# A change to a kernel

A Trainium2 kernel in raw Bass. Each change is traced through the code before it is run; then its result is given, and at the end why.

## The inputs

From the reference program:

~~~python
kernel_name = 'mk_conv_seq_d1_conv_nhwc512_4b5a4b'
_drawn_inputs = setup_inputs
def setup_inputs(seed: int = 0):
    np.random.seed(seed)
    _w = jnp.asarray
    def _rec_inputs():
        import jax
        import jax.numpy as jnp
        _gk = jax.random.key(seed)
        x = 7.22e-05 + 1 * jax.random.normal(jax.random.fold_in(_gk, 1), (8, 32, 64, 512), jnp.float32)
        return x
    x = _rec_inputs()
    def _L0_conv_setup():
        import jax, jax.numpy as jnp
        import numpy as np
        IN_DIM = 512
        REDUCED = IN_DIM // 8
        B, C, H, W = (8, 32, 64, IN_DIM)
        key = jax.random.key(seed)
        ks = jax.random.split(key, 9)
        s_in = 1.0 / np.sqrt(IN_DIM)
        inp = {'x': jax.random.normal(ks[0], (B, C, H, W), dtype=jnp.float32), 'wq': jax.random.uniform(ks[1], (IN_DIM, REDUCED), jnp.float32, -s_in, s_in), 'bq': jax.random.uniform(ks[2], (REDUCED,), jnp.float32, -s_in, s_in), 'wk': jax.random.uniform(ks[3], (IN_DIM, REDUCED), jnp.float32, -s_in, s_in), 'bk': jax.random.uniform(ks[4], (REDUCED,), jnp.float32, -s_in, s_in), 'wv': jax.random.uniform(ks[5], (IN_DIM, IN_DIM), jnp.float32, -s_in, s_in), 'bv': jax.random.uniform(ks[6], (IN_DIM,), jnp.float32, -s_in, s_in), 'wo': jax.random.uniform(ks[7], (IN_DIM, IN_DIM), jnp.float32, -s_in, s_in), 'bo': jax.random.uniform(ks[8], (IN_DIM,), jnp.float32, -s_in, s_in)}
        return inp
    _L0_conv_all = _L0_conv_setup()
    _L0_conv_in = {k: v for k, v in _L0_conv_all.items() if k in ('wq', 'bq', 'wk', 'bk', 'wv', 'bv', 'wo', 'bo', )}
    del _L0_conv_all
    return {
        "x": x,
        "L0_conv_wq": _L0_conv_in["wq"],
        "L0_conv_bq": _L0_conv_in["bq"],
        "L0_conv_wk": _L0_conv_in["wk"],
        "L0_conv_bk": _L0_conv_in["bk"],
        "L0_conv_wv": _L0_conv_in["wv"],
        "L0_conv_bv": _L0_conv_in["bv"],
        "L0_conv_wo": _L0_conv_in["wo"],
        "L0_conv_bo": _L0_conv_in["bo"],
    }
def setup_inputs(seed=0):
    import zlib
    import numpy as np
    out = dict(_drawn_inputs(seed))
    spreads = {}
    factors = {'L0_conv_bq': 7.045, 'L0_conv_bk': 8.0, 'L0_conv_bv': 3.793}
    for name, (base, spread) in spreads.items():
        noise = np.random.default_rng([zlib.crc32(name.encode()), seed]).standard_normal(out[name].shape)
        drawn = base * np.exp(spread * noise) if base else spread * noise
        out[name] = jnp.asarray(drawn.astype(out[name].dtype))
    for name, factor in factors.items():
        out[name] = (out[name] * factor).astype(out[name].dtype)
    return out
~~~

## The kernel

This version passes the check below. Lines that stand in the diff are not repeated here, as marked.

~~~python
# ... lines 1 to 16 stand in the diff
    NC = N // CH
    TPC = CH // P
# ... lines 19 to 27 stand in the diff
            return ctx.enter_context(nc.sbuf_tensor(name, shape, dt))
        def pb(name):
            return ctx.enter_context(nc.psum_tensor(name, [P, 512], fp32))
# ... lines 31 to 36 stand in the diff
        v_lo = sb("v_lo", [P, NT, D], fp32r)
        k_hl = sb("k_hl", [P, N], fp32r)
        k_one = sb("k_one", [P, N], fp32r)
        q_hh = sb("q_hh", [P, N], fp32r)
        q_lm = sb("q_lm", [P, N], fp32r)
        q_next = sb("q_next", [P, CH], fp32r)
        w_hi = sb("w_hi", [P, KT, D], fp32r)
        w_lo = sb("w_lo", [P, KT, D], fp32r)
        wkq_hi = sb("wkq_hi", [P, KT, P], fp32r)
        wkq_lo = sb("wkq_lo", [P, KT, P], fp32r)
        prob = [sb(f"prob{i}", [P, CH], fp32) for i in range(2)]
        prob_hi = [sb(f"prob_hi{i}", [P, CH], fp32r) for i in range(2)]
        prob_lo = [sb(f"prob_lo{i}", [P, CH], fp32r) for i in range(2)]
        psum_keys = sb("psum_keys", [P, CH], fp32)
        bias_row = sb("bias_row", [P, D], fp32)
        ident = sb("ident", [P, P], fp32)
        ones = sb("ones", [P, P], fp32)
        bkq = sb("bkq", [P, 1], fp32)
        bv_col = sb("bv_col", [P, KT], fp32)
        maxes = sb("maxes", [P, TPC, NC], fp32)
        neg_max = sb("neg_max", [P, TPC], fp32)
# ... lines 58 to 83 stand in the diff
        s_wkq_hi = sem("s_wkq_hi")
# ... lines 85 to 91 stand in the diff
        s_kq_hi = sem("s_kq_hi")
        s_kq_lo = sem("s_kq_lo")
        s_v_ps = sem("s_v_ps")
        s_v_hi = sem("s_v_hi")
        s_v_lo = sem("s_v_lo")
        s_xbias = sem("s_xbias")
        s_max_ps = sem("s_max_ps")
        s_max = sem("s_max")
        s_neg_max = sem("s_neg_max")
        s_row_ps = sem("s_row_ps")
        s_row = sem("s_row")
        s_q_next = sem("s_q_next")
        s_s_ps = sem("s_s_ps")
        s_prob_hi = sem("s_prob_hi")
        s_prob = sem("s_prob")
        s_prob_lo = sem("s_prob_lo")
        s_keysum = sem("s_keysum")
        s_sum_ps = sem("s_sum_ps")
        s_inv = sem("s_inv")
        s_o_ps = sem("s_o_ps")
        s_o_free = sem("s_o_free")
        block = ctx.enter_context(nc.Block())
        def read(ap):
            return ap.bitcast(fp32)
        def chunk(c):
# ... lines 117 to 156 stand in the diff
            nc.gpsimd.memset(ones[:, :], 1.0).then_inc(s_ident, 1)
            pool.wait_ge(s_ident, 2)
            nc.gpsimd.affine_select(out=ident[:, :], in_=ident[:, :], compare_op=ALU.not_equal, fill=1.0,
                                    base=0, pattern=[[-1, P]], channel_multiplier=1).then_inc(s_ident, 1)
            pool.wait_ge(s_bias, 1)
            def sum_keys(b, u, m):
                sums = b * NC * (NT - 1) + u * (NT - 1) + m - 1
                if m > 1:
                    pool.wait_ge(s_keysum, sums)
                pool.wait_ge(s_prob, b * NC * NT + u * NT + m + 1)
                before = prob[0] if m == 1 else psum_keys
                nc.gpsimd.tensor_tensor(psum_keys[:, :], before[:, :], prob[m % 2][:, :],
# ... lines 169 to 175 stand in the diff
                    for m in range(1, NT):
                        sum_keys(b, u, m)
                for m in range(1, NT):
                    sum_keys(b, LAST, m)
        @block.scalar
        def _(act):
            act.wait_ge(s_wkq_in, 64)
            nc.scalar.copy(wkq_hi[:, :, :], wkq_in).then_inc(s_wkq_hi, 1)
# ... lines 184 to 194 stand in the diff
                for dst, src in ((k_hl[0:R, s], 0), (k_one[0:R, s], 0), (q_hh[R:P, s], R), (q_hh[0:R, s], R)):
                    nc.scalar.activation(dst, kq_ps[src:src + R, :], ACT.Identity,
# ... lines 197 to 203 stand in the diff
                nc.scalar.activation(prob_hi[m % 2][:, :], s_ps[m % 2][:, :], ACT.Exp).then_inc(s_prob_hi, 1)
                if m >= 2:
                    act.wait_ge(s_prob_lo, n - 1)
                    act.wait_ge(s_keysum, b * NC * (NT - 1) + u * (NT - 1) + max(m - 2, 1))
                elif m == 0 and not first_unit:
# ... lines 209 to 230 stand in the diff
            dve.wait_ge(s_wkq_hi, 1)
# ... lines 232 to 253 stand in the diff
                    dve.wait_ge(s_kq_hi, b * 4 * NC + 4 * c + 2 * n + 2)
                    nc.vector.scalar_tensor_tensor(out=dst, in0=kq_ps[r:r + R, :], scalar=bkq[r:r + R, :],
                                                   in1=read(hi), op0=ALU.add,
# ... lines 257 to 263 stand in the diff
                    ins.then_inc(s_o_free, 1)
            def part_max(b, u, i):
                n = b * NC * NT + u * NT + i
                dve.wait_ge(s_max_ps, n + 1)
                nc.vector.tensor_reduce(maxes[:, i % TPC, i // TPC:i // TPC + 1], m_ps[i % 2][:, :],
                                        AX.X, ALU.max).then_inc(s_max, 1)
            def whole_max(b, u):
                dve.wait_ge(s_max, b * NC * NT + u * NT + NT)
                nc.vector.tensor_reduce(neg_max[:, :], maxes[:, :, :], AX.X, ALU.max,
                                        negate=True).then_inc(s_neg_max, 1)
            def max_row(b, u):
                dve.wait_ge(s_row_ps, b * NC + u + 1)
                nc.vector.tensor_copy(q_lm[R:R + 1, chunk(u)], row_ps[R:R + 1, :]).then_inc(s_row, 1)
            def prob_low(b, u, m):
                n = b * NC * NT + u * NT + m
                dve.wait_ge(s_prob, n + 1)
                nc.vector.tensor_tensor(prob_lo[m % 2][:, :], prob[m % 2][:, :], read(prob_hi[m % 2][:, :]),
                                        ALU.subtract).then_inc(s_prob_lo, 1)
            def finish(b, u, j):
                dve.wait_ge(s_o_ps, b * NT + u * TPC + j + 1)
# ... lines 284 to 305 stand in the diff
                dve.wait_ge(s_inv, b * NC + u + 1)
                finish(b, u, 0)
                if not last:
# ... lines 309 to 355 stand in the diff
            nc.tensor.matmul(s_ps[0][:, :], ones[0:1, :], bo_row, start=False, stop=True).then_inc(s_bias_ps, 1)
            pe.wait_ge(s_wkq_lo, 1)
# ... lines 358 to 374 stand in the diff
                for k in range(KT):
                    mm = product3(kq_ps[:, :], wkq_hi[:, k, :], wkq_lo[:, k, :], xt_hi[c % 2][:, k, :],
# ... lines 377 to 389 stand in the diff
                if i >= 2:
                    pe.wait_ge(s_max, b * NC * NT + u * NT + i - 1)
                j, c = i % TPC, i // TPC
                nc.tensor.matmul(m_ps[i % 2][:, :], q[:, j * P:(j + 1) * P], k_hl[:, c * CH:(c + 1) * CH],
                                 start=True, stop=True).then_inc(s_max_ps, 1)
            def turn_max(b, u):
                pe.wait_ge(s_neg_max, b * NC + u + 1)
                for j in range(TPC):
                    mm = nc.tensor.matmul(row_ps[:, j * P:(j + 1) * P],
                                          neg_max[:, j:j + 1].to_broadcast([P, P]), ident[:, :],
                                          start=True, stop=True)
                mm.then_inc(s_row_ps, 1)
            def scores(b, u, m, first_unit=False):
                n = b * NC * NT + u * NT + m
                if m >= 2 or (m == 0 and not first_unit):
                    pe.wait_ge(s_prob, n - 1)
                if m == 0:
                    pe.wait_ge(s_row, b * NC + u + 1)
                s = slice(m * P, (m + 1) * P)
                nc.tensor.matmul(s_ps[m % 2][:, :], k_hl[:, s], q_hh[:, chunk(u)], start=True, stop=False)
                nc.tensor.matmul(s_ps[m % 2][:, :], k_one[0:R + 1, s], q_lm[0:R + 1, chunk(u)],
                                 start=False, stop=True).then_inc(s_s_ps, 1)
            def weigh_v(b, u, m):
                n = b * NC * NT + u * NT + m
                first, last = m == 0, m == NT - 1
                hi, lo = prob_hi[m % 2], prob_lo[m % 2]
                pe.wait_ge(s_prob_hi, n + 1)
                if not last:
                    for j in range(TPC):
                        js = slice(j * P, (j + 1) * P)
                        if first:
                            pe.wait_ge(s_o_free, b * FREES + u * TPC + j + 1)
                        nc.tensor.matmul(o_ps[j][:, :], hi[:, js], v_hi[:, m, :], start=first, stop=False)
                        nc.tensor.matmul(o_ps[j][:, :], hi[:, js], v_lo[:, m, :], start=False, stop=False)
                    pe.wait_ge(s_prob_lo, n + 1)
                    for j in range(TPC):
                        nc.tensor.matmul(o_ps[j][:, :], lo[:, j * P:(j + 1) * P], v_hi[:, m, :],
                                         start=False, stop=False)
                    return
                pe.wait_ge(s_prob_lo, n + 1)
                for j in range(TPC):
                    js = slice(j * P, (j + 1) * P)
                    product3(o_ps[j][:, :], hi[:, js], lo[:, js], v_hi[:, m, :], v_lo[:, m, :],
                             False, True).then_inc(s_o_ps, 1)
                    if j == 0:
                        sum_rows(b, u)
            def sum_rows(b, u):
                pe.wait_ge(s_keysum, (b * NC + u + 1) * (NT - 1))
                for j in range(TPC):
                    mm = nc.tensor.matmul(sum_ps[:, j:j + 1], psum_keys[:, j * P:(j + 1) * P], ones[:, 0:1],
                                          start=True, stop=True)
                mm.then_inc(s_sum_ps, 1)
            def unit(b, u, last):
                i = 0
                for m in range(NT):
                    if m < NT - 1:
                        scores(b, u, m + 1)
# ... lines 447 to 453 stand in the diff
                            i += 1
# ... lines 455 to 484 stand in the diff
    from concourse import mybir as _mybir
# ... lines 486 to 496 stand in the diff
~~~

## The check

Each version is built for the chip and then run in the instruction-level simulator with its race detector on. The run must end, and the outputs must be finite and agree with the reference within bounds. A version can fail by a data race, a semaphore race, a deadlock, NaN or inf, wrong values, a read of memory that it has not written, or a refusal by the build. The simulator fills memory that was never written with NaN and refuses most reads of bytes that still belong to an earlier tile.

## Change 1, to the kernel above

~~~diff
--- before.py
+++ after.py
@@ -1,16 +1,15 @@
 import concourse.bass as bass
 from concourse import mybir
 from contextlib import ExitStack
-def attention_block(nc, x, wq, bq, wk, bk, wv, bv, wo, bo, out):
+def attention_block(nc, x, xT, wkq, bkq_dram, wvT, bv, wo, bo, out):
     fp32 = mybir.dt.float32
     fp32r = mybir.dt.float32r
     ALU = mybir.AluOpType
     ACT = mybir.ActivationFunctionType
     AX = mybir.AxisListType
     P = 128
-    B, H1, H2, D = x.shape
-    N = H1 * H2
-    R = wq.shape[1]
+    B, N, D = x.shape
+    R = wkq.shape[1] // 2
     KT = D // P
     NT = N // P
     CH = 512
@@ -19,9 +18,10 @@
     LAST = NC - 1
     FREES = TPC + NT
     assert 2 * R == P and NC * CH == N and KT * P == D and D == CH
-    x_v = x.rearrange("b h w d -> b (h w) d").rearrange("b (c t p) d -> b c p t d", c=NC, p=P)
-    out_v = out.rearrange("b h w d -> b (h w) d").rearrange("b (c t p) d -> b c p t d", c=NC, p=P)
-    MAX_AT = [2 if m in (1, 3, 5, 7) else 1 for m in range(12)] + [0] * (NT - 12)
+    x_v = x.rearrange("b (c p t) d -> b c p t d", c=NC, p=P)
+    out_v = out.rearrange("b (c p t) d -> b c p t d", c=NC, p=P)
+    MAX_AT = [2 if 2 <= m < 8 else 1 if 8 <= m < 12 else 0 for m in range(NT)]
+    X_AT = 4
     ROW_AT = 14
     with ExitStack() as ctx:
         def sb(name, shape, dt):
@@ -31,6 +31,7 @@
         def sem(name):
             return ctx.enter_context(nc.semaphore(name))
         xnat = sb("xnat", [P, NT, D], fp32)
+        xt_in = sb("xt_in", [P, KT, CH], fp32)
         xt_hi = [sb(f"xt_hi{i}", [P, KT, CH], fp32r) for i in range(2)]
         xt_lo = [sb(f"xt_lo{i}", [P, KT, CH], fp32r) for i in range(2)]
         v_hi = sb("v_hi", [P, NT, D], fp32r)
@@ -58,26 +59,23 @@
         inv_sum = sb("inv_sum", [P, TPC], fp32)
         wkq_in = prob[0][:, :].rearrange("p (t n) -> p t n", t=KT)
         bo_row = psum_keys[0:1, :]
-        wv_in = xnat[:, 4:8, :]
+        wvT_in = xnat[:, 4:8, :]
         wo_in = xnat[:, 8:12, :]
-        wvT = xnat[:, 12:16, :]
         o_ps = [pb(f"o_ps{i}") for i in range(TPC)]
         s_ps = [pb(f"s_ps{i}") for i in range(2)]
         m_ps = [pb(f"m_ps{i}") for i in range(2)]
-        t_ps = o_ps[0:2]
-        v_ps = o_ps[2:4]
+        v_ps = o_ps
         kq_ps = s_ps[1]
         row_ps = m_ps[0]
         sum_ps = m_ps[1]
-        s_wv_in = sem("s_wv_in")
-        s_wo_in = sem("s_wo_in")
+        s_w_in = sem("s_w_in")
+        s_b_in = sem("s_b_in")
         s_wkq_in = sem("s_wkq_in")
+        s_xt_in = sem("s_xt_in")
         s_x_in = [sem(f"s_x_in{c}") for c in range(NC)]
         s_stored = [sem(f"s_stored{c}") for c in range(NC)]
         s_ident = sem("s_ident")
         s_const = sem("s_const")
-        s_wvT_ps = sem("s_wvT_ps")
-        s_wvT = sem("s_wvT")
         s_w_ps = sem("s_w_ps")
         s_w_hi = sem("s_w_hi")
         s_w_lo = sem("s_w_lo")
@@ -85,7 +83,6 @@
         s_wkq_lo = sem("s_wkq_lo")
         s_bias_ps = sem("s_bias_ps")
         s_bias = sem("s_bias")
-        s_t_ps = sem("s_t_ps")
         s_xt_hi = sem("s_xt_hi")
         s_xt_lo = sem("s_xt_lo")
         s_kq_ps = sem("s_kq_ps")
@@ -117,40 +114,54 @@
             return bass.ds(c * CH, CH)
         @block.sync
         def _(sp):
-            sp.dma_start(wv_in, wv.rearrange("(t p) n -> p t n", p=P)).then_inc(s_wv_in, 16)
-            for half, (w, b) in enumerate(((wk, bk), (wq, bq))):
-                sp.dma_start(wkq_in[:, :, half * R:(half + 1) * R],
-                             w.rearrange("(t p) r -> p t r", p=P)).then_inc(s_wkq_in, 16)
-                sp.dma_start(bkq[half * R:(half + 1) * R, :],
-                             b.rearrange("(r a) -> r a", a=1)).then_inc(s_wkq_in, 16)
-            sp.dma_start(xnat[:, 0:TPC, :], x_v[0, 0]).then_inc(s_x_in[0], 16)
-            sp.dma_start(wo_in, wo.rearrange("(t p) n -> p t n", p=P)).then_inc(s_wo_in, 16)
+            def next_xT(b, c):
+                sp.wait_ge(s_xt_lo, b * NT + c * KT)
+                sp.dma_start(xt_in[:, :, :], xT[b, c].rearrange("p (k n) -> p k n", k=KT)).then_inc(s_xt_in, 16)
+            sp.dma_start(wvT_in, wvT.rearrange("(t p) n -> p t n", p=P)).then_inc(s_w_in, 16)
+            sp.dma_start(wo_in, wo.rearrange("(t p) n -> p t n", p=P)).then_inc(s_w_in, 16)
+            sp.dma_start(wkq_in, wkq.rearrange("(t p) r -> p t r", p=P)).then_inc(s_wkq_in, 16)
+            sp.dma_start(bkq[:, :], bkq_dram.rearrange("(r a) -> r a", a=1)).then_inc(s_wkq_in, 16)
+            sp.dma_start(xt_in[:, :, :], xT[0, 0].rearrange("p (k n) -> p k n", k=KT)).then_inc(s_xt_in, 16)
             for t in range(KT):
                 sp.dma_start(bv_col[:, t:t + 1],
-                             bv[t * P:(t + 1) * P].rearrange("(r a) -> r a", a=1)).then_inc(s_wo_in, 16)
-            sp.dma_start(bo_row, bo.rearrange("(a n) -> a n", a=1)).then_inc(s_wo_in, 16)
-            sp.wait_ge(s_wvT_ps, KT)
-            sp.dma_start(xnat[:, 4:8, :], x_v[0, 1]).then_inc(s_x_in[1], 16)
+                             bv[t * P:(t + 1) * P].rearrange("(r a) -> r a", a=1)).then_inc(s_b_in, 16)
+            sp.dma_start(bo_row, bo.rearrange("(a n) -> a n", a=1)).then_inc(s_b_in, 16)
+            sp.dma_start(xnat[:, 0:TPC, :], x_v[0, 0]).then_inc(s_x_in[0], 16)
+            sp.dma_start(xnat[:, 12:16, :], x_v[0, 3]).then_inc(s_x_in[3], 16)
+            next_xT(0, 1)
             sp.wait_ge(s_w_ps, KT)
             sp.wait_ge(s_bias_ps, 1)
+            sp.dma_start(xnat[:, 4:8, :], x_v[0, 1]).then_inc(s_x_in[1], 16)
             sp.dma_start(xnat[:, 8:12, :], x_v[0, 2]).then_inc(s_x_in[2], 16)
-            sp.dma_start(xnat[:, 12:16, :], x_v[0, 3]).then_inc(s_x_in[3], 16)
             def store(b, c):
+                unit = sp.snap(b * NC + c) if not isinstance(b, int) else b * NC + c
                 sp.wait_ge(s_o_free, b * FREES + TPC + (c + 1) * TPC)
-                sp.dma_start(out_v[b, c], xnat[:, c * TPC:(c + 1) * TPC, :]).then_inc(s_stored[c], 16)
+                sp.dma_start(out_v.rearrange("b c p t d -> (b c) p t d")[unit], xnat[:, c * TPC:(c + 1) * TPC, :]).then_inc(s_stored[c], 16)
             def load(b, c):
-                sp.wait_ge(s_stored[c], b * 16 + 16)
-                sp.dma_start(xnat[:, c * TPC:(c + 1) * TPC, :], x_v[b + 1, c]).then_inc(s_x_in[c], 16)
+                sp.wait_ge(s_stored[c], b * 16)
+                sp.dma_start(xnat[:, c * TPC:(c + 1) * TPC, :], x_v[b, c]).then_inc(s_x_in[c], 16)
             with sp.Fori(0, B - 1) as b:
-                for c in range(NC):
-                    store(b, c)
-                    if c >= 1:
-                        load(b, c - 1)
-                load(b, LAST)
+                next_xT(b, 2)
+                next_xT(b, 3)
+                next_xT(b + 1, 0)
+                store(b, 0)
+                store(b, 1)
+                load(b + 1, 0)
+                store(b, 2)
+                load(b + 1, 1)
+                next_xT(b + 1, 1)
+                store(b, LAST)
+                load(b + 1, 2)
+                load(b + 1, LAST)
+            next_xT(B - 1, 2)
+            next_xT(B - 1, 3)
+            for c in range(LAST):
+                store(B - 1, c)
+            for j in range(TPC):
+                sp.wait_ge(s_o_free, (B - 1) * FREES + TPC + LAST * TPC + j + 1)
+                sp.dma_start(out_v[B - 1, LAST, :, j, :], xnat[:, LAST * TPC + j, :]).then_inc(s_stored[LAST], 16)
             for c in range(NC):
-                store(B - 1, c)
-            for c in range(NC):
-                sp.wait_ge(s_stored[c], 16 * B)
+                sp.wait_ge(s_stored[c], 16 * B if c < LAST else 16 * (B - 1 + TPC))
         @block.gpsimd
         def _(pool):
             nc.gpsimd.memset(ident[:, :], 0.0).then_inc(s_ident, 1)
@@ -169,7 +180,8 @@
                                         ALU.add).then_inc(s_keysum, 1)
             with pool.Fori(0, B) as b:
                 for t in range(NT):
-                    pool.wait_ge(s_t_ps, b * NT + t + 1)
+                    if t % TPC == 0:
+                        pool.wait_ge(s_x_in[t // TPC], b * 16 + 16)
                     nc.gpsimd.tensor_tensor(xnat[:, t, :], xnat[:, t, :], bias_row[:, :],
                                             ALU.add).then_inc(s_xbias, 1)
                 with pool.Fori(0, LAST) as u:
@@ -184,11 +196,10 @@
             for t in range(KT):
                 act.wait_ge(s_w_ps, t + 1)
                 nc.scalar.copy(w_hi[:, t, :], o_ps[t][:, :]).then_inc(s_w_hi, 1)
-            def x_high(b, t):
-                act.wait_ge(s_t_ps, b * NT + t + 1)
-                c, i = t // TPC, t % TPC
-                nc.scalar.copy(xt_hi[c % 2][:, :, i * P:(i + 1) * P],
-                               t_ps[t % 2][:, :].rearrange("p (k n) -> p k n", k=KT)).then_inc(s_xt_hi, 1)
+            def x_high(b, c, k):
+                if k == 0:
+                    act.wait_ge(s_xt_in, b * 16 * NC + 16 * c + 16)
+                nc.scalar.copy(xt_hi[c % 2][:, k, :], xt_in[:, k, :]).then_inc(s_xt_hi, 1)
             def kq_high(b, c):
                 s = slice(c * CH, (c + 1) * CH)
                 act.wait_ge(s_kq_ps, b * NC + c + 1)
@@ -197,7 +208,7 @@
                                          bias=bkq[src:src + R, :]).then_inc(s_kq_hi, 1)
             def v_high(b, t):
                 act.wait_ge(s_v_ps, b * NT + t + 1)
-                nc.scalar.copy(v_hi[:, t, :], v_ps[t % 2][:, :]).then_inc(s_v_hi, 1)
+                nc.scalar.copy(v_hi[:, t, :], v_ps[t % TPC][:, :]).then_inc(s_v_hi, 1)
             def exps(b, u, m, first_unit=False):
                 n = b * NC * NT + u * NT + m
                 act.wait_ge(s_s_ps, n + 1)
@@ -209,22 +220,29 @@
                     act.wait_ge(s_keysum, b * NC * (NT - 1) + u * (NT - 1) - 1)
                 nc.scalar.activation(prob[m % 2][:, :], s_ps[m % 2][:, :], ACT.Exp).then_inc(s_prob, 1)
             act.wait_ge(s_wkq_lo, 1)
-            with act.Fori(0, B) as b:
-                for i in range(TPC):
-                    x_high(b, i)
+            for k in range(KT):
+                x_high(0, 0, k)
+            def batch(b, last_batch):
                 for c in range(NC):
                     kq_high(b, c)
                     for i in range(TPC):
-                        if c < LAST:
-                            x_high(b, (c + 1) * TPC + i)
+                        if c < LAST and i >= 2:
+                            x_high(b, c + 1, 2 * i - 4)
+                            x_high(b, c + 1, 2 * i - 3)
+                        if c == LAST and i == TPC - 1:
+                            exps(b, 0, 0, first_unit=True)
                         v_high(b, c * TPC + i)
-                exps(b, 0, 0, first_unit=True)
                 with act.Fori(0, LAST) as u:
                     for m in range(1, NT):
                         exps(b, u, m)
                     exps(b, u + 1, 0)
                 for m in range(1, NT):
                     exps(b, LAST, m)
+                    if not last_batch and X_AT <= m < X_AT + KT:
+                        x_high(b + 1, 0, m - X_AT)
+            with act.Fori(0, B - 1) as b:
+                batch(b, False)
+            batch(B - 1, True)
         @block.vector
         def _(dve):
             nc.vector.memset(k_one[R:R + 1, :].bitcast(fp32), 1.0).then_inc(s_const, 1)
@@ -232,22 +250,15 @@
             nc.vector.tensor_tensor(wkq_lo[:, :, :], wkq_in, read(wkq_hi[:, :, :]),
                                     ALU.subtract).then_inc(s_wkq_lo, 1)
             for t in range(KT):
-                dve.wait_ge(s_wvT_ps, t + 1)
-                nc.vector.tensor_copy(wvT[:, :, t * P:(t + 1) * P],
-                                      o_ps[t][:, :].rearrange("p (k n) -> p k n", k=KT)).then_inc(s_wvT, 1)
-            for t in range(KT):
                 dve.wait_ge(s_w_hi, t + 1)
                 nc.vector.tensor_tensor(w_lo[:, t, :], o_ps[t][:, :], read(w_hi[:, t, :]),
                                         ALU.subtract).then_inc(s_w_lo, 1)
             dve.wait_ge(s_bias_ps, 1)
             nc.vector.tensor_copy(bias_row[:, :], s_ps[0][:, :]).then_inc(s_bias, 1)
-            def x_low(b, t):
-                dve.wait_ge(s_xt_hi, b * NT + t + 1)
-                c, i = t // TPC, t % TPC
-                s = slice(i * P, (i + 1) * P)
-                nc.vector.tensor_tensor(xt_lo[c % 2][:, :, s],
-                                        t_ps[t % 2][:, :].rearrange("p (k n) -> p k n", k=KT),
-                                        read(xt_hi[c % 2][:, :, s]), ALU.subtract).then_inc(s_xt_lo, 1)
+            def x_low(b, c, k):
+                dve.wait_ge(s_xt_hi, b * NT + c * KT + k + 1)
+                nc.vector.tensor_tensor(xt_lo[c % 2][:, k, :], xt_in[:, k, :], read(xt_hi[c % 2][:, k, :]),
+                                        ALU.subtract).then_inc(s_xt_lo, 1)
             def kq_low(b, c):
                 s = slice(c * CH, (c + 1) * CH)
                 for n, (dst, hi, r) in enumerate(((k_hl[R:P, s], k_hl[0:R, s], 0), (q_lm[0:R, s], q_hh[R:P, s], R))):
@@ -257,7 +268,7 @@
                                                    op1=ALU.subtract).then_inc(s_kq_lo, 1)
             def v_low(b, t):
                 dve.wait_ge(s_v_hi, b * NT + t + 1)
-                ins = nc.vector.tensor_tensor(v_lo[:, t, :], v_ps[t % 2][:, :], read(v_hi[:, t, :]), ALU.subtract)
+                ins = nc.vector.tensor_tensor(v_lo[:, t, :], v_ps[t % TPC][:, :], read(v_hi[:, t, :]), ALU.subtract)
                 if t < NT - TPC:
                     ins.then_inc(s_v_lo, 1)
                 else:
@@ -284,22 +295,25 @@
                 tile = xnat[:, bass.ds(u * TPC + j, 1), :].rearrange("p a n -> p (a n)")
                 nc.vector.scalar_tensor_tensor(out=tile, in0=o_ps[j][:, :], scalar=inv_sum[:, j:j + 1], in1=tile,
                                                op0=ALU.mult, op1=ALU.add).then_inc(s_o_free, 1)
-            def unit(b, u, last):
+            def unit(b, u, last, last_batch=False):
                 i = 0
-                if not last:
-                    dve.wait_ge(s_max_ps, b * NC * NT + u * NT + NT)
-                    nc.vector.tensor_scalar(q_next[:, :], read(q_hh[:, chunk(u + 1)]), 1.0, None,
-                                            ALU.mult).then_inc(s_q_next, 1)
                 for m in range(NT - 1):
                     prob_low(b, u, m + 1)
-                    if not last:
-                        for _ in range(MAX_AT[m]):
-                            part_max(b, u + 1, i)
-                            i += 1
-                        if m == ROW_AT - 2:
-                            whole_max(b, u + 1)
-                        if m == ROW_AT:
-                            max_row(b, u + 1)
+                    if last and not last_batch and X_AT <= m + 1 < X_AT + KT:
+                        x_low(b + 1, 0, m + 1 - X_AT)
+                    if last:
+                        continue
+                    if m == 0:
+                        dve.wait_ge(s_max_ps, b * NC * NT + u * NT + NT)
+                        nc.vector.tensor_scalar(q_next[:, :], read(q_hh[:, chunk(u + 1)]), 1.0, None,
+                                                ALU.mult).then_inc(s_q_next, 1)
+                    for _ in range(MAX_AT[m]):
+                        part_max(b, u + 1, i)
+                        i += 1
+                    if m == ROW_AT - 2:
+                        whole_max(b, u + 1)
+                    if m == ROW_AT:
+                        max_row(b, u + 1)
                 dve.wait_ge(s_sum_ps, b * NC + u + 1)
                 dve.wait_ge(s_o_free, b * FREES + TPC + u * TPC)
                 nc.vector.reciprocal(inv_sum[:, :], sum_ps[:, 0:TPC]).then_inc(s_inv, 1)
@@ -309,47 +323,46 @@
                     prob_low(b, u + 1, 0)
                 for j in range(1, TPC):
                     finish(b, u, j)
-            with dve.Fori(0, B) as b:
-                for i in range(TPC):
-                    x_low(b, i)
+            for k in range(KT):
+                x_low(0, 0, k)
+            def batch(b, last_batch):
                 for c in range(NC):
                     kq_low(b, c)
                     for i in range(TPC):
-                        if c < LAST:
-                            x_low(b, (c + 1) * TPC + i)
+                        if c < LAST and i >= 2:
+                            x_low(b, c + 1, 2 * i - 4)
+                            x_low(b, c + 1, 2 * i - 3)
+                        if c == LAST and i == TPC - 1:
+                            max_row(b, 0)
+                            dve.wait_ge(s_kq_hi, b * 4 * NC + 4 * NC)
+                            dve.wait_ge(s_xbias, b * NT + NT)
+                            prob_low(b, 0, 0)
                         v_low(b, c * TPC + i)
-                        if i in (1, 2):
-                            part_max(b, 0, c * TPC + 2 * i - 2)
-                            part_max(b, 0, c * TPC + 2 * i - 1)
-                        if c == LAST and i == 2:
+                        if i < 2:
+                            part_max(b, 0, c * TPC + 2 * i)
+                            part_max(b, 0, c * TPC + 2 * i + 1)
+                        if c == LAST and i == 1:
                             whole_max(b, 0)
-                max_row(b, 0)
-                dve.wait_ge(s_kq_hi, b * 4 * NC + 4 * NC)
-                dve.wait_ge(s_xbias, b * NT + NT)
-                prob_low(b, 0, 0)
                 with dve.Fori(0, LAST) as u:
                     unit(b, u, False)
-                unit(b, LAST, True)
+                unit(b, LAST, True, last_batch)
+            with dve.Fori(0, B - 1) as b:
+                batch(b, False)
+            batch(B - 1, True)
         @block.tensor
         def _(pe):
             def product3(ps, stat_hi, stat_lo, mov_hi, mov_lo, first, last):
                 nc.tensor.matmul(ps, stat_hi, mov_hi, start=first, stop=False)
                 nc.tensor.matmul(ps, stat_hi, mov_lo, start=False, stop=False)
                 return nc.tensor.matmul(ps, stat_lo, mov_hi, start=False, stop=last)
-            pe.wait_ge(s_ident, 3)
-            pe.wait_ge(s_wv_in, 16)
+            pe.wait_ge(s_w_in, 32)
             for t in range(KT):
                 for k in range(KT):
-                    mm = nc.tensor.transpose(o_ps[t][:, k * P:(k + 1) * P], wv_in[:, t, k * P:(k + 1) * P],
-                                             ident[:, :])
-                mm.then_inc(s_wvT_ps, 1)
-            pe.wait_ge(s_wo_in, 16 * (KT + 2))
-            pe.wait_ge(s_wvT, KT)
-            for t in range(KT):
-                for k in range(KT):
-                    mm = nc.tensor.matmul(o_ps[t][:, :], wvT[:, k, t * P:(t + 1) * P], wo_in[:, k, :],
+                    mm = nc.tensor.matmul(o_ps[t][:, :], wvT_in[:, k, t * P:(t + 1) * P], wo_in[:, k, :],
                                           start=(k == 0), stop=(k == KT - 1))
                 mm.then_inc(s_w_ps, 1)
+            pe.wait_ge(s_b_in, 16 * (KT + 1))
+            pe.wait_ge(s_ident, 3)
             for k in range(KT):
                 nc.tensor.matmul(s_ps[0][:, :], bv_col[:, k:k + 1].to_broadcast([P, P]), wo_in[:, k, :],
                                  start=(k == 0), stop=False)
@@ -358,17 +371,8 @@
             pe.wait_ge(s_w_lo, KT)
             pe.wait_ge(s_bias, 1)
             pe.wait_ge(s_const, 1)
-            def turn_x(b, t):
-                if t >= 2:
-                    pe.wait_ge(s_xt_lo, b * NT + t - 1)
-                if t % TPC == 0:
-                    pe.wait_ge(s_x_in[t // TPC], b * 16 + 16)
-                for k in range(KT):
-                    mm = nc.tensor.transpose(t_ps[t % 2][:, k * P:(k + 1) * P], xnat[:, t, k * P:(k + 1) * P],
-                                             ident[:, :])
-                mm.then_inc(s_t_ps, 1)
             def project_kq(b, c):
-                pe.wait_ge(s_xt_lo, b * NT + (c + 1) * TPC)
+                pe.wait_ge(s_xt_lo, b * NT + (c + 1) * KT)
                 if c >= 1:
                     pe.wait_ge(s_kq_hi, b * 4 * NC + 4 * c)
                     pe.wait_ge(s_kq_lo, b * 2 * NC + 2 * c)
@@ -377,13 +381,13 @@
                                   xt_lo[c % 2][:, k, :], k == 0, k == KT - 1)
                 mm.then_inc(s_kq_ps, 1)
             def make_v(b, t):
-                if 2 <= t < NT - TPC + 2:
-                    pe.wait_ge(s_v_lo, b * (NT - TPC) + t - 1)
-                elif t >= NT - TPC + 2:
-                    pe.wait_ge(s_o_free, b * FREES + t - 1 - (NT - TPC))
+                if t >= TPC:
+                    pe.wait_ge(s_v_lo, b * (NT - TPC) + t - TPC + 1)
                 c, s = t // TPC, slice(t % TPC * P, (t % TPC + 1) * P)
                 for k in range(KT):
-                    mm = product3(v_ps[t % 2][:, :], xt_hi[c % 2][:, k, s], xt_lo[c % 2][:, k, s],
+                    if t == NT - 1 and k == KT - 1:
+                        scores(b, 0, 0, first_unit=True)
+                    mm = product3(v_ps[t % TPC][:, :], xt_hi[c % 2][:, k, s], xt_lo[c % 2][:, k, s],
                                   w_hi[:, k, :], w_lo[:, k, :], k == 0, k == KT - 1)
                 mm.then_inc(s_v_ps, 1)
             def max_product(b, u, i, q):
@@ -447,7 +451,7 @@
                     elif not last:
                         scores(b, u + 1, 0)
                     if not last:
-                        if m == 0:
+                        if m == 2:
                             pe.wait_ge(s_q_next, b * LAST + u + 1)
                         for _ in range(MAX_AT[m]):
                             max_product(b, u + 1, i, q_next)
@@ -455,30 +459,45 @@
                         if m == ROW_AT:
                             turn_max(b, u + 1)
                     weigh_v(b, u, m)
-            with pe.Fori(0, B) as b:
-                for i in range(TPC):
-                    turn_x(b, i)
+            project_kq(0, 0)
+            def batch(b, last_batch):
                 for c in range(NC):
-                    project_kq(b, c)
+                    if c >= 1:
+                        project_kq(b, c)
                     for i in range(TPC):
-                        if c < LAST:
-                            turn_x(b, (c + 1) * TPC + i)
                         make_v(b, c * TPC + i)
-                        if i == 1:
+                        if i == 0:
                             pe.wait_ge(s_kq_hi, b * 4 * NC + 4 * (c + 1))
                             pe.wait_ge(s_kq_lo, b * 2 * NC + 2 * (c + 1))
-                        if i in (1, 2):
-                            max_product(b, 0, c * TPC + 2 * i - 2, q_hh)
-                            max_product(b, 0, c * TPC + 2 * i - 1, q_hh)
-                turn_max(b, 0)
-                pe.wait_ge(s_o_free, b * FREES + TPC)
-                scores(b, 0, 0, first_unit=True)
+                        if i < 2:
+                            max_product(b, 0, c * TPC + 2 * i, q_hh)
+                            max_product(b, 0, c * TPC + 2 * i + 1, q_hh)
+                        if c == LAST and i == 2:
+                            turn_max(b, 0)
                 with pe.Fori(0, LAST) as u:
                     unit(b, u, False)
                 unit(b, LAST, True)
-                pe.wait_ge(s_o_free, b * FREES + FREES)
-_INS = ["x", "L0_conv_wq", "L0_conv_bq", "L0_conv_wk", "L0_conv_bk", "L0_conv_wv", "L0_conv_bv", "L0_conv_wo",
-        "L0_conv_bo"]
+                if not last_batch:
+                    project_kq(b + 1, 0)
+                    pe.wait_ge(s_o_free, b * FREES + FREES)
+            with pe.Fori(0, B - 1) as b:
+                batch(b, False)
+            batch(B - 1, True)
+def _laid_out(i, np):
+    x = np.ascontiguousarray(i["x"])
+    b, h, w, d = x.shape
+    p, n = 128, h * w
+    nc, t, k = n // 512, 512 // p, d // p
+    return {
+        "x": x.reshape(b, n, d),
+        "xT": x.reshape(b, nc, p, t, k, p).transpose(0, 1, 5, 4, 3, 2).reshape(b, nc, p, k * t * p),
+        "wkq": np.concatenate([i["L0_conv_wk"], i["L0_conv_wq"]], axis=1),
+        "bkq": np.concatenate([i["L0_conv_bk"], i["L0_conv_bq"]]),
+        "wvT": i["L0_conv_wv"].T,
+        "bv": i["L0_conv_bv"],
+        "wo": i["L0_conv_wo"],
+        "bo": i["L0_conv_bo"],
+    }
 def kernel(**inputs):
     import numpy as _np
     import concourse.bacc as _bacc
@@ -486,11 +505,12 @@
     from concourse.bass_utils import run_bass_kernel_spmd as _run
     nc = _bacc.Bacc("TRN2", target_bir_lowering=False, num_devices=1)
     arrays, args = {}, []
-    for name in _INS:
-        a = _np.ascontiguousarray(inputs[name])
+    for name, a in _laid_out(inputs, _np).items():
+        a = _np.ascontiguousarray(a)
         arrays[f"in_{name}_dram"] = a
         args.append(nc.dram_tensor(f"in_{name}_dram", a.shape, _mybir.dt.from_np(a.dtype), kind="ExternalInput").ap())
-    args.append(nc.dram_tensor("out_0_dram", inputs["x"].shape, _mybir.dt.float32, kind="ExternalOutput").ap())
+    n_out = arrays["in_x_dram"].shape
+    args.append(nc.dram_tensor("out_0_dram", n_out, _mybir.dt.float32, kind="ExternalOutput").ap())
     attention_block(nc, *args)
     r = _run(nc, [arrays], core_ids=[0])
-    return r.results[0]["out_0_dram"]
+    return r.results[0]["out_0_dram"].reshape(inputs["x"].shape)
~~~

### Trace

1. Hunks, in order.
 - Head: new arguments `xT, wkq, bkq_dram, wvT`; `B, N, D = x.shape`, `R = wkq.shape[1] // 2`; `x_v`/`out_v` become `(c p t)`; new `MAX_AT`, `X_AT = 4`.
 - Buffers: `xt_in` [P, KT, CH] fp32 added; `t_ps` and the `wvT` tile removed; `wvT_in` on `xnat[:, 4:8]`; `v_ps = o_ps`, four banks.
 - Semaphores: `s_w_in`, `s_b_in`, `s_xt_in` added; `s_wv_in`, `s_wo_in`, `s_wvT*`, `s_t_ps` removed; `s_wkq_in` kept.
 - SP: weights and biases load in fewer DMAs; `next_xT` added; load and store order changed; last store split in four.
 - Pool: the bias add waits on `s_x_in`.
 - ACT: `x_high` copies from `xt_in` per k; last batch peeled.
 - DVE: weight-transpose copies removed; `x_low` per k; `unit` reordered; `batch`.
 - PE: transposes removed; first waits changed; `make_v` over four banks; `scores` inside the last `make_v`; `project_kq(b + 1, 0)` at batch end.
 - Host: `_laid_out` builds the arrays; output reshaped.

2. Constants: B=8, N=2048, D=512, R=64, KT=4, NT=16, NC=4, TPC=4, LAST=3, FREES=20. The assertion holds: 2*64=128, 4*512=2048, 4*128=512.

3. Does `xt_in` still fit? KiB per partition: xnat 32, xt_in 8, xt_hi 16, xt_lo 16, v_hi 32, v_lo 32, k_hl/k_one/q_hh/q_lm 32, q_next 2, w_hi and w_lo 16, wkq_hi and wkq_lo 4, prob/prob_hi/prob_lo 12, psum_keys 2, bias_row 2, ident and ones 1. The sum is 207 KiB, or 211,968 bytes. bkq 4, bv_col 16, maxes 64, neg_max 16 and inv_sum 16 add 116, giving 212,084. The Trainium skill's SBUF page gives about 208 KiB usable, 212,992 bytes. Some hundreds of bytes remain, enough for small padding of five tiny tensors. It fits, narrowly.

4. Does the host layout agree with the on-chip one? `x.reshape(b, nc, p, t, k, p).transpose(0, 1, 5, 4, 3, 2)` puts the inner feature first, then k, t, token p. So `xt_in[f, k, t*128 + p]` is token `c*512 + p*4 + t`, feature `k*128 + f`. `x_v` puts that same token at `xnat[p, c*4 + t]`. `out_v` has the same order, so the residual, V rows and output agree. `wkq` has keys first, as the old two-half load had.

5. Start-up loads on SP, with their counts. `wvT_in` and `wo_in` give `s_w_in` 16 each, 32 in all; PE waits `pe.wait_ge(s_w_in, 32)`. Four `bv_col` columns plus `bo_row` give `s_b_in` 5*16=80; PE waits `16 * (KT + 1)` = 80. Both waits ask for the full total, so sharing a semaphore between these DMAs is harmless.

6. The same count for `s_wkq_in`. The old code ran a loop over two halves, each with one weight DMA and one bias DMA: 4*16=64. The new code has exactly two:
 `sp.dma_start(wkq_in, wkq.rearrange(...)).then_inc(s_wkq_in, 16)` and `sp.dma_start(bkq[:, :], ...).then_inc(s_wkq_in, 16)`.
 Neither is in a loop, so the total is 32. Who waits? ACT opens with `act.wait_ge(s_wkq_in, 64)`. Is that line altered? The Pool hunk covers old lines 169 to 175 and the ACT hunk begins at old 184, with `for t in range(KT):`. The wait is old line 182, between them. The Pool hunk ends at new line 187 and the ACT hunk starts at new 196, eight lines on either side, so nothing there changed. The threshold stays 64.

7. Can another increment bring `s_wkq_in` to 64? Every SP line is in the diff; the rest increment `s_w_in`, `s_xt_in`, `s_b_in`, `s_x_in` or `s_stored`. No compute instruction names `s_wkq_in`. The Trainium skill's DMA page has a DMA with completion increment 16 end at the full 16, not more. The value stops at 32 for the whole run, and ACT cannot leave its first instruction.

8. What does the stop hold up? DVE writes `k_one`, then meets `dve.wait_ge(s_wkq_hi, 1)`, whose only producer is ACT's copy after the stuck wait. PE does the W product, `s_w_ps` reaching 4, then the bias product into `s_ps[0]`, then stops at `pe.wait_ge(s_wkq_lo, 1)`, which DVE should give. Pool passes its `s_ident` wait and stops at `pool.wait_ge(s_bias, 1)`, also DVE's. SP issues its start-up loads, then `next_xT(0, 1)` waits for `s_xt_lo` ≥ 4, from DVE's `x_low`, which needs ACT's `x_high`. All five streams stand still.

9. Could a race or bad read come before the stop? PE's W product reads `xnat[:, 4:8]` and `xnat[:, 8:12]` after `s_w_in` reached 32. The early SP loads go to `xnat[:, 0:4]` and `xnat[:, 12:16]`, disjoint from the weights, and the old `wvT` tile in 12:16 is gone. `wkq_in` in `prob[0]`, `bo_row` in `psum_keys` and `xt_in` have no reader before the stop apart from PE's `bo_row`, behind `s_b_in` 80. `ones` is behind `s_ident` 3. The W product writes `o_ps`, the bias product `s_ps[0]`; no other engine has reached PSUM. Nothing fails earlier.

10. Is there a build refusal? `out_v.rearrange("b c p t d -> (b c) p t d")` merges b (stride N*D) and c (stride 512*D), which nest, since 4*512=2048. `sp.snap(b * NC + c)` turns the expression into a value. The split store `out_v[B - 1, LAST, :, j, :]` is [128, 512], as is its source tile. `scores` is called inside `make_v` before its definition in the text, but only at call time, after all definitions. The new elementwise operands are SBUF tiles on ACT and DVE, and Pool touches only SBUF. No refusal is visible.

11. Remaining places, briefly. `next_xT(b, c)` waits `s_xt_lo ≥ b*16 + 4c`: chunk (0,2) waits 8, (1,0) waits 16, all earlier chunks consumed. Since each `x_low` follows its `x_high`, `xt_in` is free and only one `s_xt_in` DMA is in flight. `load(b + 1, c)` waits `s_stored[c] ≥ 16*(b+1)`, the right store. The last store's four DMAs match `16 * (B - 1 + TPC)`. `make_v` at t=4 waits `s_v_lo` 1, the release of bank 0, and at t=15 waits 12, the last of twelve. These counts close.

12. Weighing. The one certain fault is `act.wait_ge(s_wkq_in, 64)` against a supply of 32. It does not depend on schedule, sits at ACT's first instruction, and stops the other engines before the main loops. The forecast is a hang, whether reported by the simulator or earlier.

Verdict before the run: it deadlocks (chance of passing: 2 in 100).

### Result

The version deadlocked.

~~~text
DeadlockException: Deadlock detected!
simulate(): machine quiescent with 20 timeline(s) still parked — deadlock:
  core 0 I-1232: parked on SemWait { wait: SyncWait { sync_type: semaphore, id: 117, ant_name: Some("s_wkq_hi"), wait_mode: sem_ge_imm, wait_value: Some(1), wait_reg: None }, receive_overhead_ns: 7 }
  core 0 I-205: parked on SemWait { wait: SyncWait { sync_type: semaphore, id: 120, ant_name: Some("s_bias"), wait_mode: sem_ge_imm, wait_value: Some(1), wait_reg: None }, receive_overhead_ns: 8 }
  core 0 I-2185: parked on SemWait { wait: SyncWait { sync_type: semaphore, id: 118, ant_name: Some("s_wkq_lo"), wait_mode: sem_ge_imm, wait_value: Some(1), wait_reg: None }, receive_overhead_ns: 12 }
  core 0 I-469: parked on SemWait { wait: SyncWait { sync_type: semaphore, id: 102, ant_name: Some("s_wkq_in"), wait_mode: sem_ge_imm, wait_value: Some(64), wait_reg: None }, receive_overhead_ns: 8 }
[cut]
~~~

## Trying a fix

Steps 6 and 7 found this fault. The parked `s_wkq_in` wait for 64 is ACT's first line, against a supply of 32; the waits for 1 on `s_wkq_hi`, `s_wkq_lo` and `s_bias` follow from it. The printed message is cut. The repair makes the wait ask for 32.

~~~diff
--- before.py
+++ after.py
@@ -192,5 +192,5 @@
         @block.scalar
         def _(act):
-            act.wait_ge(s_wkq_in, 64)
+            act.wait_ge(s_wkq_in, 32)
             nc.scalar.copy(wkq_hi[:, :, :], wkq_in).then_inc(s_wkq_hi, 1)
             for t in range(KT):
~~~

The two DMAs that name `s_wkq_in` bring exactly 32, so ACT starts only when both `wkq_in` and `bkq` have landed, and no later increment exists. No space or schedule is added. The main loops now run for the first time: the `scores` call inside the last `make_v`, the early `project_kq(b + 1, 0)` and the `xt_in` reuse appear ordered by their counts. Left-out lines and a hidden race remain the risk. Chance of passing: 86 in 100.

The patched version passed the check.

The run confirms that a wait for 32 lets ACT start and that the rest of the change then passes the check; the patched version was not run on a chip. The patch cures the fault: 32 is the full total of both loads, so `wkq_in` and `bkq` have landed before ACT reads them. It gives up no overlap and no part of the change, and no other printed wait on `s_wkq_in` needs mending. No run tested the reordered loads, `next_xT` or the early `project_kq` alone.

## Why change 1 failed

A wait that guards the data of several DMAs on one semaphore must ask for the sum of the increments due by that point. A smaller count could pass before all of the data has landed. A count above all that can arrive while the wait holds can never be met. The rule rests on the code's arithmetic and on the Trainium skill's DMA page, by which a DMA with increment 16 ends at the full 16. Before the change, the loop over `((wk, bk), (wq, bq))` issued four DMAs, which met the count. A chip would hang too, since nothing else raises the semaphore.

The trace in hindsight. Steps 6 and 7 decided it and hold. Of the waits that step 8 expects, SP's on `s_xt_lo` does not appear in the part of the message printed before the cut. Step 3's small padding is a guess, but its doubt about space and step 10's about refusals are settled for this build, since the run reached simulation. Step 11's counts lie beyond the stop and were not exercised by the first run; the patched version keeps those counts and passed. No second fault showed.

To carry over. When a change merges or splits DMAs that share a semaphore, recount the total increments and compare them with every wait on that semaphore, including waits on other engines that the diff leaves untouched.
